# A change to a kernel

A Trainium2 kernel in raw Bass. Each change is traced through the code before it is run; then its result is given, and at the end why.

## The inputs

From the reference program:

~~~python
kernel_name = 'mk_vit_tower_d2_tok_img256_r4_a0c09e'
~~~

The reference program's inputs, by name, type and shape:

~~~text
x: float32 [8, 3, 128, 128]
L0_tok_Wp: float32 [768, 64]
L0_tok_bp: float32 [64]
L0_tok_W1: float32 [2, 64]
L0_tok_b1: float32 [64]
L0_tok_W2: float32 [64, 64]
L0_tok_b2: float32 [64]
L0_attn_Wq: float32 [512, 64]
L0_attn_Wk: float32 [64, 64]
L0_attn_Wv: float32 [64, 64]
L0_attn_Wo: float32 [64, 512]
L0_ffn_attention_mask: float32 [8, 1, 1, 1024]
L0_ffn_wr: float32 [64, 1]
L0_ffn_br: float32 [1]
L0_ffn_w1: float32 [64, 256]
L0_ffn_b1: float32 [256]
L0_ffn_w2: float32 [256, 64]
L0_ffn_b2: float32 [64]
L1_attn_edge_index: int32 [2, 16384]
L1_attn_edge_attr: float32 [16384, 3]
L1_attn_Wq: float32 [64, 64]
L1_attn_bq: float32 [64]
L1_attn_Wk: float32 [64, 64]
L1_attn_bk: float32 [64]
L1_attn_Wv: float32 [64, 64]
L1_attn_bv: float32 [64]
L1_attn_Wo: float32 [64, 64]
L1_attn_bo: float32 [64]
L1_attn_We: float32 [3, 8]
L1_attn_be: float32 [8]
L1_ffn_router_w: float32 [8, 64]
L1_ffn_w1: float32 [8, 64, 64]
L1_ffn_b1: float32 [8, 64]
L1_ffn_w2: float32 [8, 64, 64]
L1_ffn_b2: float32 [8, 64]
~~~

## The kernel

This version passes the check below.

~~~python
import numpy as np
import concourse.bass as bass
from concourse import mybir
from contextlib import ExitStack
P = 128
BATCH, CH, SIDE, PATCH = 8, 3, 128, 16
NP = SIDE // PATCH
TOK = NP * NP
D = 64
HEADS = 8
HD = D // HEADS
EXPERTS = 8
HID = 4 * D
KX = CH * PATCH * PATCH // P
SC0 = 1.0 / float(np.sqrt(np.float32(8)))
SC0_INV = float(np.nextafter(np.float32(1) / np.float32(SC0), np.float32(4)))
FIELDS = {
    "first": [("Wp", P, KX * D), ("posW2", D + 2, D), ("posW1", 3, D), ("grid", 3, P)],
    "attn0": [("ident", P, P), ("Wq0", P, 4 * D), ("Wk0", P, D), ("WvT", D, 2 * D), ("WoT", P, 4 * D),
              ("col_idx", P, 1), ("row_pow", P, 2)],
    "mid": [("w1f", D, HID), ("w2f", P, HID // P * D), ("b2f", 1, D), ("ones_row", 1, P), ("wr", D, 1), ("br", P, 1),
            ("b1f", P, HID // P), ("eye2", P, TOK), ("earlier", P, TOK), ("Wq1", D, 2 * P), ("Wk1", D, 2 * P),
            ("Wv1", D, D), ("Wo1", D, D), ("bv_rep", P, D), ("bo_rep", P, D), ("We", 4, HEADS),
            ("bq1", P, 2), ("bk1", P, 2)],
    "moe": [("rwT", D, EXPERTS), ("w1e", D, EXPERTS * D), ("w2e", P, EXPERTS // 2 * D), ("b2e", EXPERTS, D),
            ("b1e", P, EXPERTS // 2), ("earlier8", P, EXPERTS * EXPERTS), ("sel3", 3 * EXPERTS, EXPERTS * D)],
}
def width(group):
    return sum(n for _, _, n in FIELDS[group])
def vit_tower(nc, I, packs, out):
    fp32 = mybir.dt.float32
    bf16 = mybir.dt.bfloat16
    i32 = mybir.dt.int32
    u32 = mybir.dt.uint32
    ALU = mybir.AluOpType
    ACT = mybir.ActivationFunctionType
    X = mybir.AxisListType.X
    NT = BATCH * TOK
    SLOTS = NT // P
    HALF = NT // 2
    EDGES = I["L1_attn_edge_index"].shape[1]
    ROWE = EDGES // P
    KSEL = max(1, TOK // 2) - 1
    EPS = 1e-5
    WARM = 12
    EXPO = 127
    ABSENT = D * EXPO
    ctx = ExitStack()
    with ctx:
        def sb(name, shape, dt=fp32):
            return ctx.enter_context(nc.sbuf_tensor(name, shape, dt))
        def sem(name):
            return ctx.enter_context(nc.semaphore(name))
        pack = {g: sb(f"pack_{g}", [P, width(g)]) for g in FIELDS}
        at = {}
        for g, fields in FIELDS.items():
            o = 0
            for name, parts, n in fields:
                at[name] = pack[g][0:parts, o:o + n]
                o += n
        Wp = at["Wp"].rearrange("k (q d) -> k q d", d=D)
        posW2, posW1, grid = at["posW2"], at["posW1"], at["grid"]
        ident = at["ident"]
        Wq0 = at["Wq0"].rearrange("p (k c) -> p k c", c=D)
        Wk0, WvT, col_idx, row_pow_f = at["Wk0"], at["WvT"], at["col_idx"], at["row_pow"]
        WoT = at["WoT"].rearrange("p (q d) -> p q d", d=D)
        w1f, b2f, ones_row, wr, br, b1f = at["w1f"], at["b2f"], at["ones_row"], at["wr"], at["br"], at["b1f"]
        w2f = at["w2f"].rearrange("p (k d) -> p k d", d=D)
        eye2, earlier = at["eye2"], at["earlier"]
        WqP = at["Wq1"].rearrange("d (g n) -> d g n", g=2)
        WkP = at["Wk1"].rearrange("d (g n) -> d g n", g=2)
        Wv1, Wo1, bv_rep, bo_rep, WeB, bq1, bk1 = (at[n] for n in ("Wv1", "Wo1", "bv_rep", "bo_rep", "We", "bq1", "bk1"))
        rwT, b2e, b1e = at["rwT"], at["b2e"], at["b1e"]
        w1e = at["w1e"].rearrange("d (e f) -> d e f", f=D)
        w2e = at["w2e"].rearrange("p (q d) -> p q d", d=D)
        earlier8 = at["earlier8"].rearrange("p (e f) -> p e f", e=EXPERTS)
        Xt = sb("Xt", [P, 2, KX, HALF])
        warm = sb("warm", [P, 512], bf16)
        neg_half = sb("neg_half", [P, SLOTS])
        iota16 = sb("iota16", [P, 16, P], bf16)
        row_pow = sb("row_pow", [P, 2], bf16)
        sel3 = sb("sel3", [3 * EXPERTS, 4, P], bf16)
        ident_h = sb("ident_h", [P, P], bf16)
        bq_scaled = sb("bq_scaled", [P, 2])
        G = sb("G", [D, HEADS, D])
        ids = sb("ids", [P, ROWE], i32)
        idf = sb("idf", [P, 3, ROWE])
        idb = sb("idb", [P, 4, ROWE], bf16)
        onehot = sb("onehot", [P, TOK, ROWE], bf16)
        expo = sb("expo", [P, TOK, 2], i32)
        last = sb("last", [P, 3, TOK])
        edge = sb("edge", [TOK, 4])
        edge_u = sb("edge_u", [TOK, 1], u32)
        attr = sb("attr", [TOK, 4])
        attrT = sb("attrT", [4, TOK])
        biasP = sb("biasP", [TOK, 2, P])
        kbias = sb("kbias", [P, 2, TOK])
        posh = sb("posh", [D + 2, P])
        h = [sb(f"h{i}", [P, SLOTS, D]) for i in range(5)]
        stats = sb("stats", [P, 4, SLOTS, 6])
        mv = sb("mv", [P, 4, SLOTS, 2])
        var = sb("var", [P, 4, SLOTS])
        rstd = sb("rstd", [P, 4, SLOTS])
        xn = [sb(f"xn{i}", [P, SLOTS, 2, D]) for i in range(4)]
        xT = [sb(f"xT{i}", [P, NT]) for i in range(4)]
        res = [sb(f"res{i}", [P, SLOTS, D]) for i in range(4)]
        qT0 = sb("qT0", [P, 2, BATCH, 2, TOK])
        v0 = sb("v0", [P, NT])
        top0 = sb("top0", [P, 3, SLOTS, HEADS])
        E0 = sb("E0", [P, SLOTS, HEADS, TOK])
        WoS = sb("WoS", [P, SLOTS, HEADS, D])
        M0 = sb("M0", [P, SLOTS, D])
        hid = sb("hid", [P, 2, NT])
        wall = sb("wall", [P, SLOTS, TOK])
        wdiag = sb("wdiag", [P, SLOTS, TOK])
        wcol = sb("wcol", [P, SLOTS])
        tie = sb("tie", [P, SLOTS, TOK])
        ahead = sb("ahead", [P, SLOTS, TOK])
        rank = sb("rank", [P, SLOTS])
        gate = sb("gate", [P, SLOTS])
        qT1 = sb("qT1", [P, 2, NT])
        kT1 = sb("kT1", [P, 2, NT])
        vB = sb("vB", [P, BATCH, 4, 2 * (HD + 1)])
        top1 = sb("top1", [P, SLOTS, HEADS])
        E1 = sb("E1", [P, SLOTS, HEADS, TOK])
        ET = sb("ET", [P, SLOTS, 4, P])
        rden = sb("rden", [P, SLOTS, HEADS])
        ctxn = sb("ctxn", [P, SLOTS, D])
        ctxT = sb("ctxT", [D, NT])
        lg = sb("lg", [P, SLOTS, EXPERTS])
        lgd = sb("lgd", [P, SLOTS, EXPERTS])
        lgt = sb("lgt", [P, SLOTS, EXPERTS])
        better = sb("better", [P, 3, SLOTS * EXPERTS, EXPERTS])
        erank = sb("erank", [P, SLOTS * EXPERTS])
        esel = sb("esel", [P, SLOTS, EXPERTS])
        esum = sb("esum", [P, 2, SLOTS])
        comb = sb("comb", [P, SLOTS, EXPERTS])
        combT = sb("combT", [EXPERTS, NT])
        part = sb("part", [P, 2, SLOTS, EXPERTS])
        comb3 = sb("comb3", [P, SLOTS, 3, EXPERTS], bf16)
        comb3T = sb("comb3T", [3 * EXPERTS, NT], bf16)
        ge = sb("ge", [P, 4, NT])
        gs = sb("gs", [P, 4, NT])
        psum = ctx.enter_context(nc.psum_tensor("psum", [P, 8, 512], fp32))
        B = [psum[:, i, :] for i in range(8)]
        in_ids, in_first, in_attn0, in_mid, in_moe = (sem(f"in_{n}") for n in ("ids", "first", "attn0", "mid", "moe"))
        in_x = [sem("in_x0"), sem("in_x1")]
        in_attr, out_done = sem("in_attr"), sem("out_done")
        s_warm, const_half, const_edge, const_l1, const_moe = (sem(n) for n in
                                                               ("warm_ready", "const_half", "const_edge", "const_l1", "const_moe"))
        s_posh, s_posh_ev, s_g, s_g_ev, s_bq = sem("posh_ps"), sem("posh_ready"), sem("g_ps"), sem("g_ready"), sem("bq_scaled")
        s_hot, s_expo, s_key, s_keyT = sem("onehot_ready"), sem("expo_ps"), sem("key_ready"), sem("keyT_ps")
        s_edge, s_attrT, s_attrT_ev = sem("edge_ready"), sem("attrT_ps"), sem("attrT_ready")
        s_eb, s_biasP, s_kb, s_kb_ev = sem("edgebias_ps"), sem("biasP_ready"), sem("kbias_ps"), sem("kbias_ready")
        s_emb, s_h0 = sem("emb_ps"), sem("h0_ready")
        s_h = sem("h_ready")
        s_st, s_mv, s_var, s_rstd = sem("stats_done"), sem("meanvar_done"), sem("var_ready"), sem("rstd_ready")
        s_xn, s_xt, s_xt_ev, s_res = sem("xn_ready"), sem("xT_ps"), sem("xT_ready"), sem("res_ready")
        s_q0, s_q0_ev, s_v0, s_v0_ev = sem("q0_ps"), sem("q0_ready"), sem("v0_ps"), sem("v0_ready")
        s_sc0, s_mx0, s_sub0, s_exp0 = sem("scores0_ps"), sem("max0_done"), sem("shifted0"), sem("exp0_done")
        s_sum0, s_rinv, s_wos, s_wosd = sem("sum0_done"), sem("rinv_ready"), sem("wos_ready"), sem("wos3_ready")
        s_m0, s_m0_ev, s_o0 = sem("mix0_ps"), sem("mix0_ready"), sem("attn0_ps")
        s_wr, s_hid, s_gelu, s_y, s_gate = sem("weights_ps"), sem("hid_ps"), sem("gelu_ready"), sem("ffn_ps"), sem("gate_ready")
        s_vec = sem("vector_step")
        s_q1, s_q1_ev, s_k1, s_k1_ev = sem("q1_ps"), sem("q1_ready"), sem("k1_ps"), sem("k1_ready")
        s_v1, s_v1_ev, s_h2b = sem("v1_ps"), sem("v1_ready"), sem("h2_bias_ready")
        s_sc1, s_mx1, s_sub1, s_exp1 = sem("scores1_ps"), sem("max1_done"), sem("shifted1"), sem("exp1_done")
        s_et, s_et_ev_a, s_et_ev_v, s_av = sem("ET_ps"), sem("ET_ready_act"), sem("ET_ready_dve"), sem("ctx_ps")
        s_ctx, s_ctxT, s_ctxT_ev, s_o1 = sem("ctx_ready"), sem("ctxT_ps"), sem("ctxT_ready"), sem("attn1_ps")
        s_lg, s_lgd, s_lgt, s_comb = sem("logits_ps"), sem("logit_gap"), sem("logit_tanh"), sem("comb_ready")
        s_eh, s_eg, s_cr, s_gs = sem("expert_hid_ps"), sem("expert_gelu"), sem("comb_rep_ps"), sem("expert_scaled")
        s_ct, s_ct_ev, s_fin, s_out_v, s_out_a = sem("combT_ps"), sem("combT_ready"), sem("moe_ps"), sem("out_dve"), sem("out_act")
        s_c3, s_c3_ev = sem("comb3T_ps"), sem("comb3T_ready")
        C3 = B[3][0:3 * EXPERTS, 0:NT // 2].bitcast(bf16)
        block = ctx.enter_context(nc.Block())
        def bc(ap, axis, n):
            u = ap.unsqueeze(axis)
            shape = list(u.shape)
            shape[axis] = n
            return u.broadcast_to(shape)
        @block.sync
        def _(sp):
            def load(dst, src, s):
                sp.dma_start(dst, src).then_inc(s, 16)
            load(pack["first"][:, :], packs["first"], in_first)
            load(Xt[:, 0, 0:KX // 2, :], packs["x"][:, 0, 0:KX // 2, :], in_x[0])
            load(pack["attn0"][:, :], packs["attn0"], in_attn0)
            load(Xt[:, 1, 0:KX // 2, :], packs["x"][:, 1, 0:KX // 2, :], in_x[1])
            load(pack["mid"][:, :], packs["mid"], in_mid)
            load(pack["moe"][:, :], packs["moe"], in_moe)
            out_v = out.rearrange("(c s b) t d -> c (b t) s d", c=2, s=2)
            sp.wait_ge(s_out_v, 1)
            sp.dma_start(out_v[0], h[4][:, 0:2, :]).then_inc(out_done, 16)
            sp.wait_ge(s_out_a, 1)
            sp.dma_start(out_v[1], h[4][:, 2:4, :]).then_inc(out_done, 16)
            sp.wait_ge(out_done, 32)
        @block.gpsimd
        def _(pool):
            gp = nc.gpsimd
            gp.iota(iota16[:, :, :], [[1, 16], [0, P]], base=0, channel_multiplier=0,
                    allow_small_or_imprecise_dtypes=True).then_inc(const_edge, 1)
            gp.memset(neg_half[:, :], -0.5).then_inc(const_half, 1)
            pool.wait_ge(in_attn0, 16)
            gp.tensor_copy(row_pow[:, :], row_pow_f).then_inc(const_edge, 1)
            gp.tensor_copy(ident_h[:, :], ident).then_inc(const_moe, 1)
            gp.memset(biasP[:, :, :], 0.0).then_inc(const_l1, 1)
            gp.memset(attr[:, :], 1.0).then_inc(const_l1, 1)
            gp.memset(vB[:, :, :, :], 0.0).then_inc(const_l1, 1)
            pool.wait_ge(const_l1, 3)
            for u in range(2):
                gp.memset(vB[u * TOK:(u + 1) * TOK, :, :, u * (HD + 1) + HD:u * (HD + 1) + HD + 1], 1.0).then_inc(const_l1, 1)
                pool.wait_ge(const_l1, 4 + u)
            def power(k, c):
                n = 2 * k + c
                pool.wait_ge(s_var, n + 1)
                gp.tensor_tensor(rstd[:, k, 2 * c:2 * c + 2], var[:, k, 2 * c:2 * c + 2], neg_half[:, 0:2],
                                 ALU.pow).then_inc(s_rstd, 1)
            def residual(k, c):
                n = 2 * k + c
                pool.wait_ge(s_xn, n + 1)
                sl = slice(2 * c, 2 * c + 2)
                gp.tensor_tensor(res[k][:, sl, :], h[k][:, sl, :], xn[k][:, sl, 0, :], ALU.add).then_inc(s_res, 1)
            pool.wait_ge(const_half, 1)
            power(0, 0)
            power(0, 1)
            pool.wait_ge(s_edge, 1)
            gp.indirect_dma_start(out=attr[:, 0:3], out_offset=None, in_=I["L1_attn_edge_attr"],
                                  in_offset=bass.IndirectOffsetOnAxis(ap=edge_u[:, 0:1], axis=0)).then_inc(in_attr, 16)
            for s in range(SLOTS - 1):
                pool.wait_ge(s_rinv, s + 1)
                for u in range(2):
                    gp.tensor_tensor(WoS[:, s, 4 * u:4 * u + 4, :].rearrange("p (b n) d -> p b n d", b=2),
                                     bc(WoT[:, 2 * u:2 * u + 2, :], 1, 2),
                                     bc(top0[:, 2, s, 4 * u:4 * u + 4].rearrange("p (b n) -> p b n", b=2), 3, D),
                                     ALU.mult).then_inc(s_wos, 1)
            power(1, 0)
            power(1, 1)
            pool.wait_ge(in_moe, 16)
            gp.tensor_copy(sel3[:, :, :].rearrange("k q m -> k (q m)"), at["sel3"]).then_inc(const_moe, 1)
            residual(1, 0)
            residual(1, 1)
            power(2, 0)
            power(2, 1)
            for c in range(2):
                sl = slice(2 * c, 2 * c + 2)
                gp.tensor_tensor(res[2][:, sl, :], h[2][:, sl, :], bc(bo_rep, 1, 2), ALU.add).then_inc(s_h2b, 1)
            power(3, 0)
            power(3, 1)
            residual(3, 0)
            residual(3, 1)
        @block.scalar
        def _(act):
            sc = nc.scalar
            act.dma_start(ids[:, :], I["L1_attn_edge_index"][1, :].rearrange("(p e) -> p e", p=P)).then_inc(in_ids, 16)
            for c in range(2):
                act.dma_start(Xt[:, c, KX // 2:KX, :], packs["x"][:, c, KX // 2:KX, :]).then_inc(in_x[c], 16)
            def layer_xT(k, c):
                n = 2 * k + c
                rows_ = P if k == 0 else D
                act.wait_ge(s_xt, n + 1)
                sc.activation(xT[k][0:rows_, c * HALF:(c + 1) * HALF], B[c][0:rows_, 0:HALF], ACT.Copy).then_inc(s_xt_ev, 1)
            act.wait_ge(s_posh, 1)
            sc.activation(posh[0:D, :], B[4][0:D, 0:P], ACT.Relu).then_inc(s_posh_ev, 1)
            for c in range(2):
                act.wait_ge(s_emb, c + 1)
                sc.activation(h[0][:, 2 * c:2 * c + 2, :].rearrange("p s d -> p (s d)"), B[2 + c][:, 0:P],
                              ACT.Copy).then_inc(s_h0, 1)
                if c == 0:
                    act.wait_ge(s_g, 1)
                    sc.activation(G[:, 0:HEADS:2, :], B[6][0:D, 0:256].rearrange("p (q c) -> p q c", c=D), ACT.Copy).then_inc(s_g_ev, 1)
                    sc.activation(G[:, 1:HEADS:2, :], B[5][0:D, 0:256].rearrange("p (q c) -> p q c", c=D), ACT.Copy).then_inc(s_g_ev, 1)
            for c in range(2):
                layer_xT(0, c)
                for u in range(2):
                    act.wait_ge(s_q0, 2 * c + u + 1)
                    bank = (B[4], B[5], B[6], B[2])[2 * c + u]
                    sc.activation(qT0[:, u, 4 * c:4 * c + 4, :, :].rearrange("p b q n -> p q b n"),
                                  bank[:, :].rearrange("p (q b n) -> p q b n", q=2, n=TOK), ACT.Copy).then_inc(s_q0_ev, 1)
            act.wait_ge(s_v0, 1)
            sc.activation(v0[:, :], B[3][:, :], ACT.Copy).then_inc(s_v0_ev, 1)
            for s in range(SLOTS):
                act.wait_ge(s_sub0, s + 1)
                sc.activation(E0[:, s, :, :], E0[:, s, :, :], ACT.Exp, scale=SC0).then_inc(s_exp0, 1)
            sc.preload_act_table(ACT.Gelu_apprx_tanh)
            act.wait_ge(in_mid, 16)
            sc.activation(bq_scaled[:, :], bq1, ACT.Copy, scale=SC0).then_inc(s_bq, 1)
            for c in range(2):
                act.wait_ge(s_m0, c + 1)
                bank = (B[6], B[2])[c]
                sc.activation(M0[:, 2 * c:2 * c + 2, :].rearrange("p s d -> p (s d)"), bank[:, 0:P], ACT.Copy).then_inc(s_m0_ev, 1)
            layer_xT(1, 0)
            layer_xT(1, 1)
            for c in range(2):
                act.wait_ge(s_hid, c + 1)
                for k in range(2):
                    sc.activation(hid[:, k, c * HALF:(c + 1) * HALF], B[4 + c][:, k * HALF:(k + 1) * HALF],
                                  ACT.Gelu_apprx_tanh, bias=b1f[:, k:k + 1]).then_inc(s_gelu, 1)
            sc.preload_act_table(ACT.Exp)
            layer_xT(2, 0)
            layer_xT(2, 1)
            act.wait_ge(s_bq, 1)
            for c in range(2):
                act.wait_ge(s_q1, c + 1)
                for g in range(2):
                    sc.activation(qT1[:, g, c * HALF:(c + 1) * HALF], B[4 + 2 * c][:, g * HALF:(g + 1) * HALF],
                                  ACT.Identity, bias=bq_scaled[:, g:g + 1], scale=SC0).then_inc(s_q1_ev, 1)
            def exp1(s):
                act.wait_ge(s_sub1, s + 1)
                sc.activation(E1[:, s, :, :], E1[:, s, :, :], ACT.Exp).then_inc(s_exp1, 1)
            def et_copy(s):
                act.wait_ge(s_et, s + 1)
                bank = B[(1, 2, 3, 6)[s]]
                sc.activation(ET[:, s, :, :].rearrange("p q n -> p (q n)"), bank[:, :], ACT.Copy).then_inc(s_et_ev_a, 1)
            exp1(0)
            exp1(1)
            et_copy(0)
            et_copy(1)
            exp1(2)
            exp1(3)
            et_copy(2)
            sc.preload_act_table(ACT.Gelu)
            for c in range(2):
                act.wait_ge(s_ctxT, c + 1)
                bank = (B[7], B[0])[c]
                sc.activation(ctxT[:, c * HALF:(c + 1) * HALF], bank[0:D, 0:HALF], ACT.Copy).then_inc(s_ctxT_ev, 1)
            layer_xT(3, 0)
            layer_xT(3, 1)
            act.wait_ge(in_moe, 16)
            for q in range(4):
                if q == 2:
                    act.wait_ge(s_lgd, 1)
                    sc.activation(lgt[:, :, :], lgd[:, :, :], ACT.Tanh).then_inc(s_lgt, 1)
                act.wait_ge(s_eh, q + 1)
                sc.activation(ge[:, q, :], B[4 + q][:, :], ACT.Gelu, bias=b1e[:, q:q + 1]).then_inc(s_eg, 1)
            act.wait_ge(s_ct, 1)
            sc.activation(combT[:, :], B[4][0:EXPERTS, :], ACT.Copy).then_inc(s_ct_ev, 1)
            act.wait_ge(s_fin, 1)
            act.wait_ge(s_out_v, 1)
            sc.activation(h[4][:, 2:4, :].rearrange("p s d -> p (s d)"), B[5][:, P:2 * P], ACT.Copy).then_inc(s_out_a, 1)
        @block.vector
        def _(dve):
            ve = nc.vector
            step = [0]
            def link(ins):
                step[0] += 1
                ins.then_inc(s_vec, 1)
                dve.wait_ge(s_vec, step[0])
            ve.memset(warm[:, :], 0.0).then_inc(s_warm, 1)
            ve.memset(posh[D:D + 2, :], 1.0).then_inc(s_warm, 1)
            dve.wait_ge(in_ids, 16)
            link(ve.tensor_scalar(idf[:, 0, :], ids[:, :], 0.0, float(TOK), ALU.is_lt, ALU.mult))
            link(ve.tensor_tensor(idf[:, 1, :], ids[:, :], idf[:, 0, :], ALU.add))
            link(ve.tensor_scalar(idf[:, 2, :], idf[:, 1, :], float(TOK), -1.0, ALU.min, ALU.max))
            for k in range(4):
                ins = ve.tensor_scalar(idb[:, k, :], idf[:, 2, :], float(-16 * k), None, ALU.add)
            link(ins)
            dve.wait_ge(const_edge, 1)
            for k in range(4):
                ve.tensor_tensor(onehot[:, 16 * k:16 * k + 16, :], bc(idb[:, k, :], 1, 16), iota16[:, :, :],
                                 ALU.is_equal).then_inc(s_hot, 1)
            def ln_stats(k, c):
                for s in (2 * c, 2 * c + 1):
                    ve.bn_stats(stats[:, k, s, :], h[k][:, s, :]).then_inc(s_st, 1)
                for s in (2 * c, 2 * c + 1):
                    dve.wait_ge(s_st, 4 * k + s + 1)
                    ve.bn_aggr(mv[:, k, s, :], stats[:, k, s, :]).then_inc(s_mv, 1)
                dve.wait_ge(s_mv, 4 * k + 2 * c + 2)
                ve.tensor_scalar(var[:, k, 2 * c:2 * c + 2], mv[:, k, 2 * c:2 * c + 2, 1], EPS, None,
                                 ALU.add).then_inc(s_var, 1)
            def ln_norm(k, c):
                dve.wait_ge(s_rstd, 2 * k + c + 1)
                for s in (2 * c, 2 * c + 1):
                    copies = 2 if k == 0 else 1
                    ins = ve.tensor_scalar(xn[k][:, s, 0:copies, :], bc(h[k][:, s, :], 1, copies), mv[:, k, s, 0:1],
                                           rstd[:, k, s:s + 1], ALU.subtract, ALU.mult)
                ins.then_inc(s_xn, 1)
            for c in range(2):
                dve.wait_ge(s_h0, c + 1)
                ln_stats(0, c)
                ln_norm(0, c)
            dve.wait_ge(s_expo, 4)
            dve.wait_ge(in_attn0, 16)
            link(ve.tensor_scalar(expo[:, :, :], B[7][:, 0:2 * TOK].bitcast(i32).rearrange("p (j u) -> p j u", u=2),
                                  23, None, ALU.logical_shift_right))
            link(ve.tensor_scalar(last[:, 0, :], expo[:, :, 1], 0.0, 128.0, ALU.is_gt, ALU.mult))
            link(ve.tensor_tensor(last[:, 1, :], last[:, 0, :], expo[:, :, 1], ALU.add))
            link(ve.tensor_tensor(last[:, 2, :], last[:, 1, :], expo[:, :, 0], ALU.max))
            ve.tensor_scalar(last[:, 0, :], last[:, 2, :], float(D), col_idx, ALU.mult, ALU.add).then_inc(s_key, 1)
            def softmax0_shift(s):
                c, j = s // 2, s % 2
                S = psum[:, 4 * c:4 * c + 2, j * 256:(j + 1) * 256].rearrange("p u (q t) -> p u q t", t=TOK)
                top = top0[:, 0, s, :].rearrange("p (u q) -> p u q", u=2)
                dve.wait_ge(s_sc0, c + 1)
                ve.tensor_reduce(top, S, X, ALU.max).then_inc(s_mx0, 1)
                dve.wait_ge(s_mx0, s + 1)
                ve.tensor_tensor(E0[:, s, :, :].rearrange("p (u q) t -> p u q t", u=2), S, bc(top, 3, TOK),
                                 ALU.subtract).then_inc(s_sub0, 1)
            def softmax0_sum(s):
                dve.wait_ge(s_exp0, s + 1)
                ve.tensor_reduce(top0[:, 1, s, :], E0[:, s, :, :], X, ALU.add).then_inc(s_sum0, 1)
                dve.wait_ge(s_sum0, s + 1)
                ve.reciprocal(top0[:, 2, s, :], top0[:, 1, s, :]).then_inc(s_rinv, 1)
            softmax0_shift(0)
            softmax0_shift(1)
            softmax0_sum(0)
            softmax0_sum(1)
            dve.wait_ge(s_keyT, 1)
            link(ve.tensor_reduce(edge[:, 0:1], B[7][0:TOK, 256:256 + P], X, ALU.max))
            link(ve.tensor_scalar(edge[:, 1:2], edge[:, 0:1], float(ABSENT), None, ALU.is_ge))
            link(ve.tensor_scalar(edge_u[:, 0:1], edge[:, 0:1], float(-ABSENT), 0.0, ALU.add, ALU.max))
            dve.sem_inc(s_edge, 1)
            softmax0_shift(2)
            softmax0_shift(3)
            softmax0_sum(2)
            softmax0_sum(3)
            dve.wait_ge(s_rinv, 4)
            for u in range(2):
                ve.tensor_tensor(WoS[:, 3, 4 * u:4 * u + 4, :].rearrange("p (b n) d -> p b n d", b=2),
                                 bc(WoT[:, 2 * u:2 * u + 2, :], 1, 2),
                                 bc(top0[:, 2, 3, 4 * u:4 * u + 4].rearrange("p (b n) -> p b n", b=2), 3, D),
                                 ALU.mult).then_inc(s_wosd, 1)
            for c in range(2):
                dve.wait_ge(s_o0, c + 1)
                sl = slice(2 * c, 2 * c + 2)
                ve.tensor_tensor(h[1][:, sl, :], h[0][:, sl, :], (B[3], B[7])[c][:, 0:P].rearrange("p (s d) -> p s d", s=2),
                                 ALU.add).then_inc(s_h, 1)
                dve.wait_ge(s_h, c + 1)
                ln_stats(1, c)
            ln_norm(1, 0)
            ln_norm(1, 1)
            dve.wait_ge(s_attrT, 1)
            ve.tensor_copy(attrT[:, :], B[7][0:4, 256:256 + TOK]).then_inc(s_attrT_ev, 1)
            dve.wait_ge(s_wr, 1)
            dve.wait_ge(in_mid, 16)
            link(ve.tensor_scalar(wall[:, :, :].rearrange("p s n -> p (s n)"), B[6][:, 0:256], br, None, ALU.add))
            link(ve.tensor_tensor(wdiag[:, :, :], wall[:, :, :], bc(eye2, 1, SLOTS), ALU.mult))
            link(ve.tensor_reduce(wcol[:, :], wdiag[:, :, :], X, ALU.add))
            for s in range(SLOTS):
                ins = ve.scalar_tensor_tensor(tie[:, s, :], wall[:, s, :], wcol[:, s:s + 1], earlier,
                                              ALU.is_equal, ALU.mult)
            link(ins)
            for s in range(SLOTS):
                ins = ve.scalar_tensor_tensor(ahead[:, s, :], wall[:, s, :], wcol[:, s:s + 1], tie[:, s, :],
                                              ALU.is_gt, ALU.add, accum_out=rank[:, s:s + 1])
            link(ins)
            link(ve.scalar_tensor_tensor(gate[:, :], rank[:, :], float(KSEL), wcol[:, :], ALU.is_lt, ALU.mult))
            dve.wait_ge(s_eb, 1)
            dve.wait_ge(const_l1, 1)
            ve.tensor_scalar(biasP[:, :, :].rearrange("j g (h k) -> j g h k", h=4)[:, :, :, HD:HD + 1].rearrange("j g h k -> j g (h k)"),
                             B[7][0:TOK, 448:456].rearrange("j (g h) -> j g h", g=2), edge[:, 1:2], None, ALU.mult).then_inc(s_biasP, 1)
            for c in range(2):
                dve.wait_ge(s_y, c + 1)
                dve.wait_ge(s_res, c + 1)
                for j in range(2):
                    s = 2 * c + j
                    ins = ve.scalar_tensor_tensor(h[2][:, s, :], (B[2], B[3])[c][:, j * D:(j + 1) * D], gate[:, s:s + 1],
                                                  res[1][:, s, :], ALU.mult, ALU.add)
                ins.then_inc(s_h, 1)
                dve.wait_ge(s_h, 2 + c + 1)
                ln_stats(2, c)
            ln_norm(2, 0)
            ln_norm(2, 1)
            dve.wait_ge(s_kb, 1)
            for g in range(2):
                ins = ve.tensor_scalar(kbias[:, g, :], B[7][:, 320 + g * TOK:320 + (g + 1) * TOK], bk1[:, g:g + 1],
                                       None, ALU.add)
            ins.then_inc(s_kb_ev, 1)
            dve.wait_ge(s_kb_ev, 1)
            for c in range(2):
                dve.wait_ge(s_k1, c + 1)
                for g in range(2):
                    ve.tensor_tensor(kT1[:, g, c * HALF:(c + 1) * HALF].rearrange("p (b n) -> p b n", n=TOK),
                                     B[5 + 2 * c][:, g * HALF:(g + 1) * HALF].rearrange("p (b n) -> p b n", n=TOK),
                                     bc(kbias[:, g, :], 1, 4), ALU.add).then_inc(s_k1_ev, 1)
            dve.wait_ge(const_l1, 5)
            def softmax1_shift(s):
                c, j = s // 2, s % 2
                S = psum[:, 4 * c:4 * c + 4, j * P:(j + 1) * P].rearrange("p q (g t) -> p q g t", t=TOK)
                top = top1[:, s, :].rearrange("p (q g) -> p q g", g=2)
                dve.wait_ge(s_sc1, c + 1)
                ve.tensor_reduce(top, S, X, ALU.max).then_inc(s_mx1, 1)
                dve.wait_ge(s_mx1, s + 1)
                ve.tensor_tensor(E1[:, s, :, :].rearrange("p (q g) t -> p q g t", g=2), S, bc(top, 3, TOK),
                                 ALU.subtract).then_inc(s_sub1, 1)
            for s in range(SLOTS):
                softmax1_shift(s)
            dve.wait_ge(s_v1, 1)
            for u in range(2):
                half = slice(u * TOK, (u + 1) * TOK)
                ins = ve.tensor_tensor(vB[half, :, :, u * (HD + 1):u * (HD + 1) + HD],
                                       B[0][half, :].rearrange("p (b q k) -> p b q k", b=BATCH, k=HD)[:, :, 4 * u:4 * u + 4, :],
                                       bc(bv_rep[half, :].rearrange("p (q k) -> p q k", k=HD)[:, 4 * u:4 * u + 4, :], 1, BATCH),
                                       ALU.add)
            ins.then_inc(s_v1_ev, 1)
            dve.wait_ge(s_et, 4)
            ve.tensor_copy(ET[:, 3, :, :].rearrange("p q n -> p (q n)"), B[6][:, :]).then_inc(s_et_ev_v, 1)
            for c in range(2):
                sl = slice(2 * c, 2 * c + 2)
                C = (B[4], B[5])[c][:, 0:2 * HEADS * (HD + 1)].rearrange("p (s q k) -> p s q k", s=2, k=HD + 1)
                dve.wait_ge(s_av, c + 1)
                link(ve.reciprocal(rden[:, sl, :], C[:, :, :, HD]))
                for g in range(2):
                    ins = ve.tensor_tensor(ctxn[:, sl, 32 * g:32 * g + 32].rearrange("p s (q k) -> p s q k", k=HD),
                                           C[:, :, g:HEADS:2, 0:HD], bc(rden[:, sl, g:HEADS:2], 3, HD), ALU.mult)
                ins.then_inc(s_ctx, 1)
            for c in range(2):
                sl = slice(2 * c, 2 * c + 2)
                dve.wait_ge(s_o1, c + 1)
                dve.wait_ge(s_h2b, c + 1)
                ve.tensor_tensor(h[3][:, sl, :], res[2][:, sl, :], (B[1], B[2])[c][:, 0:P].rearrange("p (s d) -> p s d", s=2),
                                 ALU.add).then_inc(s_h, 1)
                dve.wait_ge(s_h, 4 + c + 1)
                ln_stats(3, c)
            ln_norm(3, 0)
            ln_norm(3, 1)
            dve.wait_ge(s_lg, 1)
            link(ve.tensor_copy(lg[:, :, :].rearrange("p s e -> p (s e)"), B[3][:, 0:SLOTS * EXPERTS]))
            dve.wait_ge(in_moe, 16)
            other = bc(lg[:, :, :], 2, EXPERTS)
            own = bc(lg[:, :, :], 3, EXPERTS)
            bt = [better[:, n, :, :].rearrange("p (s e) f -> p s e f", e=EXPERTS) for n in range(3)]
            link(ve.tensor_tensor(bt[0], other, own, ALU.is_equal))
            link(ve.tensor_tensor(bt[1], bt[0], bc(earlier8, 1, SLOTS), ALU.mult))
            link(ve.tensor_tensor(bt[2], other, own, ALU.is_gt))
            link(ve.tensor_tensor(bt[0], bt[1], bt[2], ALU.add))
            link(ve.tensor_reduce(erank[:, :], better[:, 0, :, :], X, ALU.add))
            lgs = lg[:, :, :].rearrange("p s e -> p (s e)")
            sel = esel[:, :, :].rearrange("p s e -> p (s e)")
            link(ve.scalar_tensor_tensor(sel, erank[:, :], 2.0, lgs, ALU.is_lt, ALU.mult))
            link(ve.tensor_reduce(esum[:, 0, :], esel[:, :, :], X, ALU.add))
            link(ve.tensor_scalar(esum[:, 1, :], esum[:, 0, :], 0.5, None, ALU.mult))
            ve.tensor_tensor(lgd[:, :, :], lg[:, :, :], bc(esum[:, 1, :], 2, EXPERTS), ALU.subtract).then_inc(s_lgd, 1)
            dve.wait_ge(s_lgt, 1)
            link(ve.tensor_scalar(sel, lgt[:, :, :].rearrange("p s e -> p (s e)"), 0.5, 0.5, ALU.mult, ALU.add))
            ve.scalar_tensor_tensor(comb[:, :, :].rearrange("p s e -> p (s e)"), erank[:, :], 2.0, sel,
                                    ALU.is_lt, ALU.mult).then_inc(s_comb, 1)
            dve.wait_ge(s_comb, 1)
            link(ve.tensor_copy(comb3[:, :, 0, :], comb[:, :, :]))
            link(ve.tensor_tensor(part[:, 0, :, :], comb[:, :, :], comb3[:, :, 0, :], ALU.subtract))
            link(ve.tensor_copy(comb3[:, :, 1, :], part[:, 0, :, :]))
            link(ve.tensor_tensor(part[:, 1, :, :], part[:, 0, :, :], comb3[:, :, 1, :], ALU.subtract))
            ve.tensor_copy(comb3[:, :, 2, :], part[:, 1, :, :]).then_inc(s_comb, 1)
            dve.wait_ge(s_c3, 1)
            ve.tensor_copy(comb3T[:, :], C3[:, :]).then_inc(s_c3_ev, 1)
            for q in range(4):
                dve.wait_ge(s_eg, q + 1)
                dve.wait_ge(s_cr, q + 1)
                ve.tensor_tensor(gs[:, q, :], ge[:, q, :], (B[2], B[1], B[0], B[3])[q][:, :], ALU.mult).then_inc(s_gs, 1)
            dve.wait_ge(s_fin, 1)
            ve.tensor_copy(h[4][:, 0:2, :].rearrange("p s d -> p (s d)"), B[5][:, 0:P]).then_inc(s_out_v, 1)
        @block.tensor
        def _(pe):
            mm = nc.tensor.matmul
            def tr(o, i, n):
                return nc.tensor.transpose(o, i, ident[0:n, 0:n])
            def keep_clock(bank, n):
                for _ in range(n):
                    mm(B[bank][:, :], lhsT=warm[:, 0:P], rhs=warm[:, :], start=True, stop=True)
            pe.wait_ge(s_warm, 1)
            keep_clock(0, WARM)
            pe.wait_ge(in_first, 16)
            mm(B[4][0:D, 0:P], lhsT=posW1, rhs=grid, start=True, stop=True).then_inc(s_posh, 1)
            def embed(c):
                pe.wait_ge(in_x[c], 32)
                for j in range(2):
                    o = B[2 + c][:, j * D:(j + 1) * D]
                    for q in range(KX):
                        mm(o, lhsT=Xt[:, c, q, j * P:(j + 1) * P], rhs=Wp[:, q, :], start=(q == 0), stop=False)
                    if c == 0 and j == 0:
                        pe.wait_ge(s_posh_ev, 1)
                        pe.wait_ge(s_warm, 2)
                    ins = mm(o, lhsT=posh[:, :], rhs=posW2, start=False, stop=True)
                ins.then_inc(s_emb, 1)
            def last_rows(k):
                pe.wait_ge(s_hot, k + 1)
                pe.wait_ge(const_edge, 2)
                for j in range(16 * k, 16 * k + 16):
                    ins = mm(B[7][:, 2 * j:2 * j + 2], lhsT=onehot[:, j, :], rhs=row_pow[:, :], start=True, stop=True)
                ins.then_inc(s_expo, 1)
            def layer_xT(k, c):
                pe.wait_ge(s_xn, 2 * k + c + 1)
                for j in range(2):
                    s = 2 * c + j
                    if k == 0:
                        ins = tr(B[c][:, j * P:(j + 1) * P], xn[k][:, s, :, :], P)
                    else:
                        ins = tr(B[c][0:D, j * P:(j + 1) * P], xn[k][:, s, 0, :], P)
                ins.then_inc(s_xt, 1)
            embed(0)
            pe.wait_ge(in_attn0, 16)
            for k in range(4):
                mm(B[6][0:D, k * D:(k + 1) * D], lhsT=Wq0[0:D, k, :], rhs=Wk0[0:D, :], start=True, stop=True)
                ins = mm(B[5][0:D, k * D:(k + 1) * D], lhsT=Wq0[D:P, k, :], rhs=Wk0[D:P, :], start=True, stop=True)
            ins.then_inc(s_g, 1)
            embed(1)
            keep_clock(1, 6)
            layer_xT(0, 0)
            def queries0(c):
                pe.wait_ge(s_xt_ev, c + 1)
                for u in range(2):
                    if c == 0 and u == 0:
                        pe.wait_ge(s_g_ev, 2)
                    if c == 1 and u == 0:
                        pe.wait_ge(s_h0, 2)
                    bank = (B[4], B[5], B[6], B[2])[2 * c + u]
                    for q in range(2):
                        ins = mm(bank[:, q * HALF:(q + 1) * HALF], lhsT=G[:, 4 * u + 2 * q:4 * u + 2 * q + 2, :],
                                 rhs=xT[0][0:D, c * HALF:(c + 1) * HALF], start=True, stop=True)
                    ins.then_inc(s_q0, 1)
            def scores0(c):
                pe.wait_ge(s_q0_ev, 2 * c + 2)
                for j in range(2):
                    for b in range(2):
                        keep_clock(7, 0 if c == 0 else 0)
                        tok = c * HALF + j * P + b * TOK
                        for n in range(2):
                            for par in range(2):
                                q = 4 * j + 2 * b + n
                                ins = mm(B[4 * c + par][:, q * TOK:(q + 1) * TOK],
                                         lhsT=qT0[par * D:(par + 1) * D, n, 4 * c + 2 * j + b, :, :],
                                         rhs=xT[0][par * D:(par + 1) * D, tok:tok + TOK], start=True, stop=True)
                ins.then_inc(s_sc0, 1)
            keep_clock(1, 6)
            for k in range(4):
                last_rows(k)
                keep_clock(1, 2)
            queries0(0)
            layer_xT(0, 1)
            pe.wait_ge(s_xt_ev, 2)
            scores0(0)
            queries0(1)
            mm(B[3][:, :], lhsT=WvT, rhs=xT[0][0:D, :], start=True, stop=True).then_inc(s_v0, 1)
            pe.wait_ge(s_key, 1)
            tr(B[7][0:TOK, 256:256 + P], last[:, 0, :], P).then_inc(s_keyT, 1)
            scores0(1)
            pe.wait_ge(s_q0_ev, 4)
            keep_clock(6, 6)
            for c in range(2):
                bank = (B[6], B[2])[c]
                for j in range(2):
                    s = 2 * c + j
                    pe.wait_ge(s_exp0, s + 1)
                    if s < 3:
                        pe.wait_ge(s_wos, 2 * s + 2)
                    else:
                        pe.wait_ge(s_wosd, 2)
                    if s == 0:
                        pe.wait_ge(s_q0_ev, 4)
                    for q in range(4):
                        for b in range(2):
                            ins = mm(bank[b * D:(b + 1) * D, j * D:(j + 1) * D], lhsT=E0[:, s, 4 * (q // 2) + 2 * b + q % 2, :],
                                     rhs=WoS[:, s, 4 * (q // 2) + 2 * b + q % 2, :], start=(q == 0), stop=(q == 3))
                ins.then_inc(s_m0, 1)
                pe.wait_ge(s_m0_ev, c + 1)
                pe.wait_ge(s_v0_ev, 1)
                if c == 1:
                    pe.wait_ge(s_edge, 1)
                for b in range(2):
                    for j in range(2):
                        tok = c * HALF + j * P + b * TOK
                        ins = mm((B[3], B[7])[c][b * D:(b + 1) * D, j * D:(j + 1) * D], lhsT=v0[b * D:(b + 1) * D, tok:tok + TOK],
                                 rhs=M0[b * D:(b + 1) * D, 2 * c + j, :], start=True, stop=True)
                ins.then_inc(s_o0, 1)
            pe.wait_ge(in_mid, 16)
            keep_clock(0, 6)
            layer_xT(1, 0)
            layer_xT(1, 1)
            pe.wait_ge(s_h, 2)
            pe.wait_ge(in_attr, 16)
            tr(B[7][0:4, 256:256 + TOK], attr[:, :], TOK).then_inc(s_attrT, 1)
            for c in range(2):
                pe.wait_ge(s_xt_ev, 2 + c + 1)
                for k in range(2):
                    ins = mm(B[4 + c][:, k * HALF:(k + 1) * HALF], lhsT=w1f[:, k * P:(k + 1) * P],
                             rhs=xT[1][0:D, c * HALF:(c + 1) * HALF], start=True, stop=True)
                ins.then_inc(s_hid, 1)
            for b in range(2):
                rhs = xT[1][0:D, :].rearrange("d (s b n) -> d s b n", b=2, n=TOK)[:, :, b, :]
                ins = mm(B[6][b * D:(b + 1) * D, 0:256], lhsT=wr.broadcast_to([D, D]), rhs=rhs, start=True, stop=True)
            ins.then_inc(s_wr, 1)
            pe.wait_ge(s_attrT_ev, 1)
            mm(B[7][0:TOK, 448:456], lhsT=attrT[:, :], rhs=WeB, start=True, stop=True).then_inc(s_eb, 1)
            for c in range(2):
                pe.wait_ge(s_gelu, 2 * c + 2)
                for j in range(2):
                    s = 2 * c + j
                    o = (B[2], B[3])[c][:, j * D:(j + 1) * D]
                    for k in range(2):
                        mm(o, lhsT=hid[:, k, s * P:(s + 1) * P], rhs=w2f[:, k, :], start=(k == 0), stop=False)
                    ins = mm(o, lhsT=ones_row, rhs=b2f, start=False, stop=True)
                ins.then_inc(s_y, 1)
            pe.wait_ge(s_biasP, 1)
            for g in range(2):
                ins = mm(B[7][:, 320 + g * TOK:320 + (g + 1) * TOK], lhsT=biasP[:, g, :], rhs=ident[0:TOK, 0:TOK],
                         start=True, stop=True)
            ins.then_inc(s_kb, 1)
            keep_clock(0, 6)
            layer_xT(2, 0)
            layer_xT(2, 1)
            for c in range(2):
                pe.wait_ge(s_xt_ev, 4 + c + 1)
                src = xT[2][0:D, c * HALF:(c + 1) * HALF]
                for g in range(2):
                    ins = mm(B[4 + 2 * c][:, g * HALF:(g + 1) * HALF], lhsT=WqP[:, g, :], rhs=src, start=True, stop=True)
                ins.then_inc(s_q1, 1)
                if c == 1:
                    pe.wait_ge(s_kb_ev, 1)
                for g in range(2):
                    ins = mm(B[5 + 2 * c][:, g * HALF:(g + 1) * HALF], lhsT=WkP[:, g, :], rhs=src, start=True, stop=True)
                ins.then_inc(s_k1, 1)
            def scores1(c):
                pe.wait_ge(s_q1_ev, 2 * c + 2 if c == 0 else 4)
                pe.wait_ge(s_k1_ev, 2 * c + 2)
                for j in range(2):
                    for g in range(2):
                        if c == 0:
                            keep_clock(4, 0)
                        col = (2 * j + g) * TOK
                        for hh in range(4):
                            rows_ = slice(32 * hh, 32 * hh + HD + 1)
                            for b in range(2):
                                tok = c * HALF + j * P + b * TOK
                                ins = mm(B[4 * c + hh][b * D:(b + 1) * D, col:col + TOK], lhsT=qT1[rows_, g, tok:tok + TOK],
                                         rhs=kT1[rows_, g, tok:tok + TOK], start=True, stop=True)
                ins.then_inc(s_sc1, 1)
            def values1():
                pe.wait_ge(s_sub1, 2)
                for b in range(BATCH):
                    for u in range(2):
                        ins = mm(B[0][u * D:(u + 1) * D, b * D:(b + 1) * D], lhsT=xT[2][0:D, b * TOK:(b + 1) * TOK],
                                 rhs=Wv1, start=True, stop=True)
                ins.then_inc(s_v1, 1)
            def probsT(s):
                pe.wait_ge(s_exp1, s + 1)
                bank = B[(1, 2, 3, 6)[s]]
                for q in range(4):
                    ins = tr(bank[:, q * P:(q + 1) * P], E1[:, s, 2 * q:2 * q + 2, :], P)
                ins.then_inc(s_et, 1)
            def context(c):
                for j in range(2):
                    s = 2 * c + j
                    if s < 3:
                        pe.wait_ge(s_et_ev_a, s + 1)
                    else:
                        pe.wait_ge(s_et_ev_v, 1)
                    for q in range(4):
                        for b in range(2):
                            col = (j * 4 + q) * 2 * (HD + 1)
                            ins = mm((B[4], B[5])[c][b * D:(b + 1) * D, col:col + 2 * (HD + 1)],
                                     lhsT=ET[:, s, q, b * TOK:(b + 1) * TOK], rhs=vB[:, 2 * s + b, q, :], start=True, stop=True)
                ins.then_inc(s_av, 1)
            scores1(0)
            scores1(1)
            values1()
            probsT(0)
            probsT(1)
            probsT(2)
            pe.wait_ge(s_v1_ev, 1)
            pe.wait_ge(s_sub1, 4)
            context(0)
            probsT(3)
            context(1)
            for c in range(2):
                pe.wait_ge(s_ctx, c + 1)
                for j in range(2):
                    ins = tr((B[7], B[0])[c][0:D, j * P:(j + 1) * P], ctxn[:, 2 * c + j, :], P)
                ins.then_inc(s_ctxT, 1)
            for c in range(2):
                pe.wait_ge(s_ctxT_ev, c + 1)
                for j in range(2):
                    s = 2 * c + j
                    ins = mm((B[1], B[2])[c][:, j * D:(j + 1) * D], lhsT=ctxT[:, s * P:(s + 1) * P], rhs=Wo1,
                             start=True, stop=True)
                ins.then_inc(s_o1, 1)
            pe.wait_ge(s_ctxT_ev, 2)
            keep_clock(0, 6)
            layer_xT(3, 0)
            layer_xT(3, 1)
            pe.wait_ge(in_moe, 16)
            pe.wait_ge(s_xt_ev, 8)
            for s in range(SLOTS):
                ins = mm(B[3][:, s * EXPERTS:(s + 1) * EXPERTS], lhsT=xT[3][0:D, s * P:(s + 1) * P], rhs=rwT,
                         start=True, stop=True)
            ins.then_inc(s_lg, 1)
            for q in range(4):
                mm(B[4 + q][:, :], lhsT=w1e[:, 2 * q:2 * q + 2, :], rhs=xT[3][0:D, :], start=True, stop=True).then_inc(s_eh, 1)
            keep_clock(2, 6)
            pe.wait_ge(s_comb, 2)
            pe.wait_ge(const_moe, 2)
            for s in range(SLOTS):
                ins = nc.tensor.transpose(C3[:, s * P:(s + 1) * P], comb3[:, s, :, :], ident_h[:, :])
            ins.then_inc(s_c3, 1)
            pe.wait_ge(s_c3_ev, 1)
            for q in range(4):
                mm((B[2], B[1], B[0], B[3])[q][:, :], lhsT=sel3[:, q, :], rhs=comb3T[:, :], start=True, stop=True).then_inc(s_cr, 1)
            pe.wait_ge(s_eg, 1)
            for s in range(SLOTS):
                ins = tr(B[4][0:EXPERTS, s * P:(s + 1) * P], comb[:, s, :], P)
            ins.then_inc(s_ct, 1)
            pe.wait_ge(s_eg, 2)
            pe.wait_ge(s_res, 4)
            F = B[5]
            mm(F[:, 0:256], lhsT=ident, rhs=res[3][:, :, :].rearrange("p s d -> p (s d)"), start=True, stop=True)
            pe.wait_ge(s_ct_ev, 1)
            for s in range(SLOTS):
                mm(F[:, s * D:(s + 1) * D], lhsT=combT[:, s * P:(s + 1) * P], rhs=b2e, start=False, stop=False,
                   skip_group_check=True)
            for q in range(4):
                pe.wait_ge(s_gs, q + 1)
                for s in range(SLOTS):
                    ins = mm(F[:, s * D:(s + 1) * D], lhsT=gs[:, q, s * P:(s + 1) * P], rhs=w2e[:, q, :], start=False,
                             stop=(q == 3), skip_group_check=True)
            ins.then_inc(s_fin, 1)
_OUTS = [((8, 64, 64), 'float32')]
def kernel(**inputs):
    import numpy as _np
    import concourse.bacc as _bacc
    from concourse import mybir as _mybir
    from concourse.bass_utils import run_bass_kernel_spmd as _run
    nc = _bacc.Bacc("TRN2", target_bir_lowering=False, num_devices=1)
    I = {name: _np.asarray(value) for name, value in inputs.items()}
    f4 = _np.float32
    def blocks(a, axis):
        a = _np.moveaxis(a, axis, -1)
        o = _np.zeros(a.shape[:-1] + (2, 4, 32), f4)
        o[..., :HD] = a.reshape(a.shape[:-1] + (2, 4, HD))
        return o.reshape(a.shape[:-1] + (2, P))
    n = _np.arange(NP, dtype=f4) / f4(NP - 1)
    t = _np.arange(P) % TOK
    grid = _np.stack([_np.tile(_np.repeat(n, NP), 2), _np.tile(_np.tile(n, NP), 2), _np.ones(P, f4)])
    r = _np.arange(P)
    row_pow = _np.zeros((P, 2), f4)
    row_pow[:64, 0] = f4(4) ** _np.arange(64)
    row_pow[64:, 1] = f4(4) ** _np.arange(64)
    ones_at = _np.zeros((P, 2), f4)
    ones_at[HD::32] = SC0_INV
    bq = blocks(I["L1_attn_bq"], 0).T.copy()
    bq[HD::32] = ones_at[HD::32]
    e8 = _np.arange(EXPERTS)
    sel3 = _np.zeros((3 * EXPERTS, EXPERTS, D), f4)
    sel3[_np.arange(3 * EXPERTS), _np.tile(e8, 3)] = 1
    wo = I["L0_attn_Wo"].reshape(D, TOK, 2, 2, 2)
    fields = {
        "Wp": I["L0_tok_Wp"].reshape(KX, P, D).transpose(1, 0, 2),
        "posW2": _np.concatenate([I["L0_tok_W2"], I["L0_tok_b2"][None], I["L0_tok_bp"][None]]),
        "posW1": _np.concatenate([I["L0_tok_W1"], I["L0_tok_b1"][None]]),
        "grid": grid,
        "ident": _np.eye(P, dtype=f4),
        "Wq0": I["L0_attn_Wq"].reshape(4, P, D).transpose(1, 0, 2),
        "Wk0": _np.concatenate([I["L0_attn_Wk"]] * 2),
        "WvT": _np.concatenate([I["L0_attn_Wv"].T] * 2, axis=1),
        "WoT": wo.transpose(3, 1, 4, 2, 0),
        "col_idx": r.astype(f4)[:, None],
        "row_pow": row_pow,
        "w1f": I["L0_ffn_w1"],
        "w2f": I["L0_ffn_w2"].reshape(HID // P, P, D).transpose(1, 0, 2),
        "b2f": I["L0_ffn_b2"],
        "ones_row": _np.ones((1, P), f4),
        "wr": I["L0_ffn_wr"],
        "br": _np.broadcast_to(I["L0_ffn_br"], (P, 1)),
        "b1f": I["L0_ffn_b1"].reshape(HID // P, P).T,
        "eye2": (t[:, None] == _np.arange(TOK)).astype(f4),
        "earlier": (_np.arange(TOK) < t[:, None]).astype(f4),
        "Wq1": blocks(I["L1_attn_Wq"], 1),
        "Wk1": blocks(I["L1_attn_Wk"], 1),
        "Wv1": I["L1_attn_Wv"],
        "Wo1": I["L1_attn_Wo"],
        "bv_rep": _np.broadcast_to(I["L1_attn_bv"], (P, D)),
        "bo_rep": _np.broadcast_to(I["L1_attn_bo"], (P, D)),
        "We": _np.concatenate([I["L1_attn_We"], I["L1_attn_be"][None]]),
        "bq1": bq,
        "bk1": blocks(I["L1_attn_bk"], 0).T,
        "rwT": I["L1_ffn_router_w"].T,
        "w1e": I["L1_ffn_w1"].transpose(1, 0, 2),
        "w2e": I["L1_ffn_w2"].reshape(EXPERTS // 2, P, D).transpose(1, 0, 2),
        "b2e": I["L1_ffn_b2"],
        "b1e": I["L1_ffn_b1"].reshape(EXPERTS // 2, P).T,
        "earlier8": _np.broadcast_to((e8 < e8[:, None]).astype(f4).reshape(-1), (P, EXPERTS * EXPERTS)),
        "sel3": sel3,
    }
    arrays = {}
    for group, parts in FIELDS.items():
        packed = _np.zeros((P, width(group)), f4)
        o = 0
        for name, rows, cols in parts:
            packed[:rows, o:o + cols] = fields[name].reshape(rows, cols)
            o += cols
        arrays[group] = packed
    x = I["x"].reshape(2, 4, CH, NP, PATCH, NP, PATCH)
    x = x.transpose(2, 4, 6, 0, 1, 3, 5).reshape(KX, P, 2, 4 * TOK)
    arrays["x"] = _np.ascontiguousarray(x.transpose(1, 2, 0, 3))
    packs = {}
    for name in list(arrays):
        a = arrays.pop(name)
        arrays[f"in_{name}_dram"] = a
        packs[name] = nc.dram_tensor(f"in_{name}_dram", a.shape, _mybir.dt.from_np(a.dtype), kind="ExternalInput").ap()
    args = {}
    for name in ("L1_attn_edge_index", "L1_attn_edge_attr"):
        a = _np.ascontiguousarray(I[name])
        arrays[f"in_{name}_dram"] = a
        args[name] = nc.dram_tensor(f"in_{name}_dram", a.shape, _mybir.dt.from_np(a.dtype), kind="ExternalInput").ap()
    outs = []
    for i, (shape, dtype) in enumerate(_OUTS):
        dt = _mybir.dt.from_np(_np.dtype(dtype))
        outs.append(nc.dram_tensor(f"out_{i}_dram", shape, dt, kind="ExternalOutput").ap())
    vit_tower(nc, args, packs, outs[0])
    r = _run(nc, [arrays], core_ids=[0])
    return r.results[0]["out_0_dram"]
~~~

## The check

Each version is built for the chip and then run in the instruction-level simulator with its race detector on. The run must end, and the outputs must be finite and agree with the reference within bounds. A version can fail by a data race, a semaphore race, a deadlock, NaN or inf, wrong values, a read of memory that it has not written, or a refusal by the build. The simulator fills memory that was never written with NaN and refuses most reads of bytes that still belong to an earlier tile.

## Change 1, to the kernel above

~~~diff
--- before.py
+++ after.py
@@ -611,7 +611,7 @@
                 pe.wait_ge(s_q0_ev, 2 * c + 2)
                 for j in range(2):
                     for b in range(2):
-                        keep_clock(7, 0 if c == 0 else 0)
+                        keep_clock(7, 1 if c == 0 else 0)
                         tok = c * HALF + j * P + b * TOK
                         for n in range(2):
                             for par in range(2):
~~~

### Trace

1. The diff has one hunk. In `scores0(c)`, `keep_clock(7, 0 if c == 0 else 0)` becomes `keep_clock(7, 1 if c == 0 else 0)`. It touches PSUM bank 7 (`B[7][:, :]`, 512 fp32 columns, 128 partitions) and reads `warm`. No semaphore, shape or other index changes.

2. Trip count. `scores0(0)` runs `j` in 0..1 and `b` in 0..1, so four extra matmuls are issued, at (0,0), (0,1), (1,0) and (1,1). Each is `mm(B[bank][:, :], lhsT=warm[:, 0:P], rhs=warm[:, :], start=True, stop=True)`, which overwrites all 512 columns of bank 7 with zeros. `scores0(1)` gets a count of 0 and adds none.

3. Operand legality. `warm` is [128, 512] bf16, filled by `ve.memset(warm[:, :], 0.0).then_inc(s_warm, 1)`, and PE passed `pe.wait_ge(s_warm, 1)` at its start. The output is 512 fp32 columns, exactly one bank. The operands match the earlier `keep_clock` calls and are written before use. Nothing fails here.

4. What does bank 7 hold at that point? `last_rows(k)` for k = 0..3 writes `B[7][:, 2 * j:2 * j + 2]` for j = 0..63, columns 0..127, and raises `s_expo` to 4. PE issues these before `queries0(0)`, `layer_xT(0, 1)` and `scores0(0)`. Matmuls complete in program order, so the PE-to-PE overwrite is itself ordered.

5. Who reads those columns? VectorE does: `dve.wait_ge(s_expo, 4)`, `dve.wait_ge(in_attn0, 16)`, then `tensor_scalar(expo[:, :, :], B[7][:, 0:2 * TOK].bitcast(i32)...)`, linked on `s_vec`. Question: does PE wait on anything raised after this read before its first bank 7 zero write?

6. PE's waits between `last_rows(3)` and the new matmul, one at a time:
   - `queries0(0)`: `s_xt_ev` >= 1 and `s_g_ev` >= 2, both raised by ScalarE.
   - `layer_xT(0, 1)`: `s_xn` >= 2, raised by the second `ln_norm(0, c)`. That stands on the VectorE queue before the `s_expo` wait and the expo read.
   - `s_xt_ev` >= 2: the ScalarE copy of bank 1 after `s_xt` 2.
   - `scores0(0)`: `s_q0_ev` >= 2, ScalarE copies of banks 4 and 5.

7. Could ScalarE carry the order indirectly? Up to `s_q0_ev` 2 and `s_xt_ev` 2 it waits on `s_posh`, `s_emb`, `s_g`, `s_xt` and `s_q0`, all raised by PE. None comes from VectorE after the expo read. The Pool path only offers `s_rstd` for k = 0, consumed before `s_xn` 2. No indirect edge exists.

8. The first edge that would cover the read is `pe.wait_ge(s_key, 1)`, raised by the last step of the key chain. PE reaches it after `scores0(0)`, `queries0(1)` and the `v0` matmul, too late for the four new writes. The old bank 7 transpose into columns 256..383 was covered by it; the new writes are not.

9. So the full-bank TensorE write and the VectorE read of columns 0..127 are unordered. If the zeros land first, every exponent reads 0, `last` is just `col_idx`, and the edge lookup picks wrong rows. If they overlap, the Trainium skill's PSUM page describes a bank collision, since same bank and quadrant on two engines at once is an error. In timing they are close: both follow `s_xn` 2, VectorE right away if `s_expo` is already 4.

10. Remaining bank 7 users. The `s_keyT` transpose comes later on PE, after the zero writes, and VectorE reads it after `s_keyT`. The attention output in bank 7, `attrT` and the edge bias are also written afterwards with `start=True`. These are untouched. No wait count changes, so no deadlock arises; no increments were added, so no semaphore race arises.

11. Weighing. The missing order between bank 7's new zero writes and the `expo` read exists on every schedule, because no semaphore path joins them. The race detector should meet it before any wrong value reaches the output comparison; wrong values are only possible, depending on timing. The forecast is a data race on PSUM bank 7.

Verdict before the run: it fails with a data race (chance of passing: 3 in 100).

### Result

The version failed with a data race.

~~~text
PsumBankConflict: PSUM bank conflict (core 0): PE WRITE(psum) and the earlier DVE READ(psum) both use PSUM bank 7, partitions 0-31, and nothing orders them: the earlier instruction is DVE instruction #28 and engine PE is only synchronized with DVE instructions through #27.
Prior Instruction I-271 : DVE TensorScalarPtr wait:S[in_attn0]>=16 out=[dt.int32@expo_set:[[128, 128], [1, 128]]] in=[dt.int32@psum_set+3584:[[4096, 128], [1, 128]], 23] op0=AluOpType.logical_shift_right reverse0=False op1=AluOpType.bypass reverse1=False apply_transpose=False is_tensor_scalar_addr=False is_scalar_tensor_tensor=False is_tensor_tensor_scan=False negate_second_output=False  update:S[vector_step]++1
Current Instruction I-695 :  PE Matmult wait:S[q0_ready]>=2 out=[dt.float32@psum_set+3584:[[4096, 128], [1, 512]]] in=[dt.bfloat16@warm_set:[[512, 128], [1, 512]], dt.bfloat16@warm_set:[[512, 128], [1, 128]]] start_tensor_calc=True stop_tensor_calc=True tile_size=(128, 128) tile_position=(0, 0) 
~~~

## Trying a fix

Steps 5 to 9 found this fault. I-271, DVE #28, is the `expo` read of bank 7; I-695 is the first new zero matmul, waiting only for `q0_ready` 2. That orders DVE through #27. The clock matmuls need a bank whose reader is already ordered: bank 6.

~~~diff
--- before.py
+++ after.py
@@ -612,5 +612,5 @@
                 for j in range(2):
                     for b in range(2):
-                        keep_clock(7, 1 if c == 0 else 0)
+                        keep_clock(6, 1 if c == 0 else 0)
                         tok = c * HALF + j * P + b * TOK
                         for n in range(2):
~~~

Bank 6 held the products that ScalarE copied into `G`; PE waited for `s_g_ev` 2 in `queries0(0)`. Its next user is `queries0(1)` on PE, which overwrites all 512 columns before ScalarE reads them. Banks 0 and 1 would lose scores. All four matmuls remain and no semaphore count changes. The remaining risk is a bank 6 reader missed here or a second fault hidden behind the first; the printed code shows neither. Chance of passing: 96 in 100.

The patched version passed the check.

The patched version passes, so the run confirms that bank 6 has the order it needs; it was not run on a chip. The patch cures the fault without adding a wait and keeps all four matmuls, giving up only the choice of bank 7. One reading in the try is false: "That orders DVE through #27" credits `q0_ready` 2, but the order comes from `s_xn` 2 in `layer_xT(0, 1)`.

## Why change 1 failed

Two engines that use one PSUM bank and quadrant need a semaphore path between the accesses, whatever the columns or values. The rule is the simulator message's, and the Trainium skill's PSUM page says that an overlap raises an error and spoils data. A chip is therefore exposed too, though whether the timing hits there was not run.

Before the change, the count of 0 emitted no bank 7 write there, and `pe.wait_ge(s_key, 1)` protected the next one.

The trace in hindsight. The forecast of the trace was right. Steps 5 to 8 decided it: they list the PE waits after `last_rows(3)`, place `s_xn` at 2 before the `expo` read, and place `s_key` too late.

Step 10 says more than the printed code shows in one detail: "`attrT` and the edge bias are also written afterwards with `start=True`". The `attrT` values reach bank 7 through `tr(B[7][0:4, 256:256 + TOK], attr[:, :], TOK)`, which prints no `start`, so the flag of that transpose cannot be read from the code. Nothing in the finding rests on it.

The result settles that the detector meets the race. How close the two accesses are in time, raised in step 9, stays not run. The patched version's pass agrees that the choice of bank was the fault, not the added matmuls as such.

To carry over. When a filler matmul is added or given a nonzero count, find the last earlier instruction on every other engine that reads or writes the PSUM bank it overwrites. Then name a wait already passed on PE whose increment comes, directly or through a chain of waits, from that instruction, a later compute instruction or a drain of its engine; a later wait such as `s_key` does not count. The bank must also hold nothing that is still to be read, which rules out banks 0 and 1 here.
